# A change to a kernel

A Trainium2 kernel in raw Bass. Each change is traced through the code before it is run; then its result is given, and at the end why.

## The inputs

From the reference program:

~~~python
kernel_name = 'mk_seq_preln_d1_jaxref_r8_d9fec9'
~~~

The reference program's inputs, by name, type and shape:

~~~text
L0_attn_x: float32 [4, 1024, 128]
L0_attn_w_in: float32 [128, 128]
L0_attn_b_in: float32 [128]
L0_attn_conv_w: float32 [128, 128, 3]
L0_attn_conv_b: float32 [128]
L0_attn_A_log: float32 [128, 16]
L0_attn_D: float32 [128]
L0_attn_w_B: float32 [16, 128]
L0_attn_b_B: float32 [16]
L0_attn_w_C: float32 [16, 128]
L0_attn_b_C: float32 [16]
L0_attn_w_d1: float32 [8, 128]
L0_attn_b_d1: float32 [8]
L0_attn_w_d2: float32 [128, 8]
L0_attn_b_d2: float32 [128]
L0_attn_w_out: float32 [128, 128]
L0_attn_b_out: float32 [128]
L0_ffn_positions: int32 [128]
L0_ffn_theta: float32 [32]
L0_ffn_gamma1: float32 [128]
L0_ffn_gamma2: float32 [128]
L0_ffn_q_w: float32 [128, 1024]
L0_ffn_q_b: float32 [1024]
L0_ffn_k_w: float32 [128, 1024]
L0_ffn_k_b: float32 [1024]
L0_ffn_v_w: float32 [128, 1024]
L0_ffn_v_b: float32 [1024]
L0_ffn_o_w: float32 [1024, 128]
L0_ffn_o_b: float32 [128]
L0_ffn_router_w: float32 [128, 31]
L0_ffn_router_b: float32 [31]
L0_ffn_sh_w1: float32 [128, 128]
L0_ffn_sh_b1: float32 [128]
L0_ffn_sh_w2: float32 [128, 128]
L0_ffn_sh_b2: float32 [128]
L0_ffn_re_w1: float32 [31, 128, 128]
L0_ffn_re_b1: float32 [31, 128]
L0_ffn_re_w2: float32 [31, 128, 128]
L0_ffn_re_b2: float32 [31, 128]
~~~

## The kernel

This version passes the check below. Parts that the changes do not touch are left out, as marked.

~~~python
from contextlib import ExitStack
import numpy as np
import concourse.bass as bass
from concourse import mybir
ALU = mybir.AluOpType
ACT = mybir.ActivationFunctionType
AX_X = mybir.AxisListType.X
F32 = mybir.dt.float32
F32R = mybir.dt.float32r
BF16 = mybir.dt.bfloat16
P = 128
BATCH, SEQ, DM = 4, 1024, 128
TILES = SEQ // P
HALF = 512
HALVES = SEQ // HALF
TPH = HALF // P
STATES = 16
DT_RANK = 8
HEADS, HD = 16, 64
PAIRS = HEADS // 2
EXPERTS = 32
ROUTED = 31
TOP = 3
SLOTS = 4
SPLITS = PAIRS + 1
UNITS = EXPERTS * HALVES
HG_BUFS = 4
DOWN_LAG = 3
EPS = 1e-5
SCALE = HD ** -0.5
MASKED = -1e30
HIGHEST = 3e38
ENGINES = 5
C_B_IN, C_CONV_B, C_B_D1, C_B_D2, C_D, C_THETA, C_SIGN = range(7)
C_ALOG = 7
C_B1 = C_ALOG + STATES
C_QK = C_B1 + EXPERTS
NCOLS = C_QK + 4 * PAIRS
TWO_PI_A = 6.28125
TWO_PI_B = float(np.float32(np.round((2 * np.pi - TWO_PI_A) * 2.0 ** 17) / 2.0 ** 17))
TWO_PI_C = float(np.float32(2 * np.pi - TWO_PI_A - TWO_PI_B))
ROUNDER = float(1.5 * 2 ** 23)
PI_BELOW = 3.1415925
QUARTER = P // 4
UNITS_A = 2 * TILES
GROUPS = 2 * TILES + TILES
def unit(t):
    return t // 2, t % 2
def width(t):
    return P * (t // 2 + 1)
def cuts(t):
    w = width(t)
    return [(k, min(k + HALF, w)) for k in range(0, w, HALF)]
def group_at(t):
    return t if t < TILES else TILES + 2 * (t - TILES)
PT_STEP = (TPH - 1, TILES - 1)
PT_BLOCKS = tuple(PT_STEP[c] * (TPH - 1) + TPH * (c + 1) for c in range(HALVES))
PV_ALL = TPH + TILES
PV_FIRST = (0, TPH)
def pv_place(c, j):
    first = max(j - TPH * c, 0)
    at = PT_STEP[c] * first + j
    return slice(at, PT_STEP[c] * (TPH - 1) + j + 1, PT_STEP[c]), P * first
X_ALL = 14 * PAIRS
X_PAIR = 14
PROLOGUE_BANK = (7, 4, 5, 6)
V_AT = (9, 10)
SPREAD_AT, OUTPUT_AT = (12, 8), (14, 11)
PV_NEW_AT, PV_OLD_AT = (11, 12), (1, 3, 5, 7)
NORM_AT = (0, 1, 2, 4, 6)
SUM_SLOT = 3
HIGH_AT = {5: (0, 0), 6: (0, 1), 9: (1, 0), 10: (1, 1)}
LOW_AT = {7: 0, 8: 1}
def parts(n, slots, t):
    each = n // len(slots)
    return tuple(range(each * slots.index(t), each * (slots.index(t) + 1)))
def proj_bank(k):
    return 3 if k in (1, 3, 5) else 7
def x_at(p, kind, k, first, last):
    base = X_PAIR * p + 8
    if kind == "proj":
        return base + k + (2 if first else 0)
    if kind == "old":
        return base + (k if last else (8, 11)[k])
    if kind == "vals":
        return base + k + (10 if first else 9)
    return base + k + (2 if last else 12)
def program(nc, ins, out):
    with ExitStack() as ctx:
        def sb(name, shape, dt=F32, where=None):
            return (where or ctx).enter_context(nc.sbuf_tensor(name, shape, dt))
        def sem(name):
            return ctx.enter_context(nc.semaphore(name))
# ... lines 94 to 174 left out
        probsT = [sb(f"probsT{c}", [P, 2, PT_BLOCKS[c], P], F32, a_ctx) for c in range(HALVES)]
        least = sb("least", [P, UNITS_A], F32, a_ctx)
        row_sums = sb("row_sums", [P, UNITS_A], F32, a_ctx)
        inverse = sb("inverse", [P, UNITS_A], F32, a_ctx)
        inverse_wide = sb("inverse_wide", [P, HALF], F32, a_ctx)
        factors = sb("factors", [P, HALF], F32, a_ctx)
# ... lines 181 to 217 left out
        ps = ctx.enter_context(nc.psum_tensor("ps", [P, 8, HALF], F32))
        def banks(a, n=2):
            return ps[:, a:a + n, :].rearrange("p a n -> p (a n)")
        T_BANK = 4
        CTX_BANK, X_BANK = 6, 7
# ... lines 223 to 256 left out
        DOWN_FREE = HALVES * SLOTS
        CREDITS = [(y_stored, 16), (a_taken, 2), (v_taken, 2), (scanned, 2), (bx_ready, 1),
# ... lines 259 to 264 left out
            def __init__(self, eng, s, base=0):
                self.eng, self.s, self.base, self.n = eng, s, base, 0
            def did(self, made):
                made.then_inc(self.s, 1)
                self.n += 1
            def wait(self):
                self.eng.wait_ge(self.s, self.base + self.n)
            def link(self, made):
                self.did(made)
                self.wait()
        PARTS, V_ANGLES, V_FIRST, V_STEPS, V_OUTS, A_OUTS, A_STEPS = 3, 14, 23, 118, 6, 20, 7
        GATE_BANK = 6
        def part_end(eng, k):
            eng.sem_inc(passed, 1)
            eng.drain().then_inc(part_done, 1)
            eng.wait_ge(part_done, ENGINES * k)
            eng.sem_inc(passed, 1)
        R_CONV, R_GATED, R_BOTH, R_NEXT, R_NEXT_ALL, R_OUT = range(6)
        RSTDS = 6
        def root_at(b, k):
            return 2 + b * RSTDS + k + 1
        def both(t):
            return t.rearrange("p i d -> p (i d)")
# ... lines 288 to 296 left out
        ALL_IN = 16 * len(loads)
# ... lines 298 to 300 left out
            def load_x(i):
                sp.dma_start(xin[:, :, :], ins["x"][bass.ds(i, 1), :, :].rearrange("o (i p) d -> p (o i) d", p=P)
                             ).then_inc(x_in, 16)
# ... lines 304 to 312 left out
                def load_pair(pair, buf):
                    sp.dma_start(w_pair[buf][:, :, :], ins["w_pairs"][bass.ds(pair, 1), :, :, :].rearrange(
                        "o p s n -> p (o s) n")).then_inc(w_pair_in[buf], 16)
# ... lines 316 to 340 left out
        def pool_copy(pool, dst, src):
            return pool.tensor_scalar(dst, src, 1.0, 0.0, ALU.mult, ALU.add)
        P_STEPS = 3
        @block.gpsimd
        def _(pool):
# ... lines 346 to 360 left out
            def inverse_root(at, n, eps=EPS):
                pool.wait_ge(ms_ready, at)
                pool.sem_inc(passed, 1)
                pool.tensor_scalar(ms[:, 0:n], ms[:, 0:n], eps, None, ALU.add).then_inc(ms_plus, 1)
                pool.wait_ge(ms_plus, at)
                pool.tensor_tensor(rstd[:, 0:n], ms[:, 0:n], neg_half[:, 0:n], ALU.pow).then_inc(rstd_ready, 1)
            inverse_root(1, TILES)
            inverse_root(2, 1)
            with pool.Fori(0, BATCH) as b:
# ... lines 370 to 372 left out
                steps.link(pool.tensor_tensor(resid[:, :, :], resid[:, :, :],
                                              b_out_r.unsqueeze(1).broadcast_to((P, TILES, P)), ALU.add))
                inverse_root(root_at(b, R_CONV), 1)
                pool.sem_inc(passed, 1)
                with pool.Fori(0, STATES // 2) as r:
                    for k in range(2):
# ... lines 379 to 382 left out
                        pool.tensor_tensor(cs[:, k, :], state[:, k, :], c_rows[:, k, :], ALU.mult).then_inc(cs_ready, 1)
                inverse_root(root_at(b, R_GATED), TILES)
                part_end(pool, PARTS * b + 2)
                inverse_root(root_at(b, R_BOTH), TILES, 0.0)
                pool.wait_ge(y_stored, 16 * b + 16)
                pool.wait_ge(tok_ready, 3 * b + 2)
                pool.tensor_tensor(acc[:, :, :], xa[:, :, :], o_b_r.unsqueeze(1).broadcast_to((P, TILES, P)),
                                   ALU.add).then_inc(acc_ready, 1)
                def split_pair(s, turn_of, par, used):
                    pool.wait_ge(w_pair_in[par], 16 * (b * (SPLITS // 2 + (1 - par)) + turn_of + 1))
                    if used is not None:
                        pool.wait_ge(x_out, X_ALL * b + used)
                    pool.sem_inc(passed, 1)
                    pool_copy(pool, w_pair_high[par][:, :, :], w_pair[par][:, :, :]).then_inc(w_pair_high_ready, 1)
                    pool.wait_ge(w_pair_high_ready, SPLITS * b + s + 1)
                    pool.tensor_tensor(w_pair_low[par][:, :, :], w_pair[par][:, :, :],
                                       w_pair_high[par][:, :, :].bitcast(F32), ALU.subtract).then_inc(w_pair_split, 1)
                    pool.wait_ge(w_pair_split, SPLITS * b + s + 1)
                def widen(n, c, read):
                    pool.wait_ge(inverted, 2 * n + c + 1 + 2)
                    if read is not None:
                        pool.wait_ge(x_out, X_ALL * b + read + 1)
                    pool.sem_inc(passed, 1)
                    pool_copy(pool, inverse_wide[:, :].rearrange("p (t d) -> p t d", d=HD),
                              inverse[:, TILES * c:TILES * (c + 1)].unsqueeze(2).broadcast_to((P, TILES, HD))
                              ).then_inc(inv_ready, 1)
                    pool.wait_ge(inv_ready, 2 * n + c + 1)
# ... lines 410 to 432 left out
                def input_roots():
                    inverse_root(root_at(b, R_NEXT), TILES)
                    pool.wait_ge(rstd_ready, root_at(b, R_NEXT))
                    inverse_root(root_at(b, R_NEXT_ALL), 1)
                    pool.wait_ge(rstd_ready, root_at(b, R_NEXT_ALL))
                def step(p, par, first):
                    n = b * PAIRS + p
                    if not first:
                        widen(n - 1, 1, x_at(p, "proj", 0, False, False) - 2)
                    prepare(p + 1, 1 - par, lambda k: x_at(p, "proj", k, first, False),
                            lambda: widen(n, 0, None if first else x_at(p, "old", 0, False, False)))
                split_pair(0, 0, 0, None)
                split_pair(1, 0, 1, None)
# ... lines 446 to 449 left out
                with pool.Fori(0, PAIRS // 2 - 1) as r:
                    for k in range(2):
                        p = 2 * r + 1 + k
                        step(p, 1 - k, False)
                        split_pair(p + 2, r + 1 + k, 1 - k, x_at(p, "proj", 0, False, False))
                n = b * PAIRS + PAIRS - 1
                widen(n - 1, 1, x_at(PAIRS - 1, "old", 0, False, True) - 2)
# ... lines 457 to 459 left out
                part_end(pool, PARTS * b + 3)
                inverse_root(root_at(b, R_OUT), TILES)
                pool.wait_ge(ms_ready, root_at(b, R_OUT))
                steps.link(pool.tensor_tensor(both(resid[:, :, :]), both(resid[:, :, :]), both(acc[:, :, :]), ALU.add))
                pool.wait_ge(tok_ready, 3 * b + 4)
# ... lines 465 to 480 left out
        def _(act):
# ... lines 482 to 487 left out
            def input_projection(at, normed):
                act.wait_ge(v_norm, normed)
                for c in range(2):
                    act.wait_ge(a_out, at + c + 1)
                    act.activation(xnT_m[:, c * HALF:(c + 1) * HALF], ps[:, c, :], ACT.Identity, bias=x_shift[:, :],
                                   scale=x_scale[:, :]).then_inc(a_taken, 1)
                for c in range(2):
                    act.wait_ge(a_out, at + 2 + c + 1)
                    act.activation(hpad[:, 1 + c * HALF:1 + (c + 1) * HALF], ps[:, c, :], ACT.Identity,
                                   bias=cols[:, C_B_IN:C_B_IN + 1]).then_inc(a_taken, 1)
            input_projection(0, 1)
            with act.Fori(0, BATCH) as b:
                def take(k, n, dst, func, bias=0.0, scale=1.0):
                    act.wait_ge(a_out, b * A_OUTS + k + 1)
                    act.activation(dst, ps[0:n, k % 2, :], func, bias=bias, scale=scale).then_inc(a_taken, 1)
                def col(c, n=P):
                    return cols[0:n, c:c + 1]
# ... lines 505 to 546 left out
                def high(n, par, k, h):
                    own = slice(HD * h, HD * h + HD)
                    act.wait_ge(roped_ready, 4 * n + 2 * k + 2 + 2)
                    act.activation((q_split, k_high)[k][par][h][own, :], roped[own, k, :], ACT.Copy,
                                   scale=(-SCALE, 1.0)[k]).then_inc(high_a, 1)
                def exponentials(n, t):
                    act.wait_ge(least_ready, UNITS_A * n + t + 1)
                    if t in (0, TILES):
                        act.wait_ge(inverted, 2 * n + t // TILES + 1)
                    act.activation(probs[:, t % 2, 0:width(t)], banks(2 * (t % 2))[:, 0:width(t)], ACT.Exp,
                                   bias=least[:, t:t + 1], scale=-1.0, accum_out=row_sums[:, t:t + 1]).then_inc(e_done, 1)
                def keep_turned(n, t):
                    i, h = unit(t)
                    c, first = divmod(i, TPH)
                    for k, (k0, k1) in enumerate(cuts(t)):
                        g = group_at(t) + k
                        act.wait_ge(t_out, GROUPS * n + g + 1)
                        act.wait_ge(pv_out, PV_ALL * n + (TPH, PV_ALL)[c])
                        at = PT_STEP[c] * first
                        dst = probsT[c][:, h, at + k0 // P:at + k1 // P, :].rearrange("p j q -> p (j q)")
                        act.activation(dst, ps[:, T_BANK + g % 2, 0:k1 - k0], ACT.Copy).then_inc(t_taken, 1)
                def keep_factors(n, c, x):
                    act.wait_ge(x_out, X_ALL * b + x + 1)
                    act.wait_ge(ctx_ready, 2 * n + c + 1)
                    act.activation(factors[:, :], ps[:, X_BANK, :], ACT.Copy).then_inc(x_taken, 1)
                def step(p, par, first, last):
                    n = b * PAIRS + p
                    for t in range(UNITS_A):
                        exponentials(n, t)
                        if t == SPREAD_AT[1] and not first:
                            keep_factors(n - 1, 1, x_at(p, "old", 0, first, last))
                        if t == SPREAD_AT[0]:
                            keep_factors(n, 0, x_at(p, "own", 0, first, last))
                        if t in HIGH_AT and not last:
                            high(n + 1, 1 - par, *HIGH_AT[t])
                        if t > 0:
                            keep_turned(n, t - 1)
                        elif not first:
                            keep_turned(n - 1, UNITS_A - 1)
                for k in range(2):
                    for h in range(2):
# ... lines 588 to 592 left out
                step(PAIRS - 1, 1, False, True)
                keep_turned(b * PAIRS + PAIRS - 1, UNITS_A - 1)
                keep_factors(b * PAIRS + PAIRS - 1, 1, X_ALL - 2)
                part_end(act, PARTS * b + 3)
# ... lines 597 to 603 left out
                def gelu(e, c):
                    k = HALVES * (b * EXPERTS + e) + c
                    act.wait_ge(hid_out, k + 1)
                    act.wait_ge(hg_ready, k + 1)
                    act.sem_inc(passed, 1)
                    act.activation(hid[:, c, :], ps[:, c, :], ACT.Gelu,
                                   bias=cols[:, bass.ds(C_B1 + e, 1)]).then_inc(hid_ready, 1)
                def high_of_hg(e, buf, c):
                    k = HALVES * (b * EXPERTS + e) + c
                    act.wait_ge(hg_ready, k + 1 + 2)
                    act.wait_ge(down_done, k + 1 + DOWN_FREE - HG_BUFS)
                    act.activation(hg_high[:, buf, :], hg[:, buf, :], ACT.Copy).then_inc(hg_high_ready, 1)
# ... lines 616 to 638 left out
        def _(dve):
            dve.wait_ge(first_in, 16 * len(first_loads))
            su = Steps(dve, v_setup)
            def slink(made):
                su.did(made)
                dve.wait_ge(v_setup, su.n)
# ... lines 645 to 665 left out
            def root(at, made):
                made.then_inc(ms_ready, 1)
                dve.wait_ge(rstd_ready, at)
            def moments(src, n):
                for i in range(n):
                    st.did(dve.bn_stats(stats[:, i, :], src(i)))
                st.wait()
                dve.sem_inc(passed, 1)
                for i in range(n):
                    st.did(dve.bn_aggr(mv[:, i, :], stats[:, i, :]))
                st.wait()
            def mean_squares(at):
                st.link(dve.tensor_tensor(ms[:, :], mv[:, :, 0], mv[:, :, 0], ALU.mult))
                root(at, dve.tensor_tensor(ms[:, :], ms[:, :], mv[:, :, 1], ALU.add))
            def normed(dst, src, last):
                for i in range(TILES):
                    made = dve.tensor_scalar(dst[:, i, :], src(i), mv[:, i, 0:1], rstd[:, i:i + 1],
                                             ALU.subtract, ALU.mult)
                    last(i, made)
            def signal_last(s):
                return lambda i, made: made.then_inc(s, 1) if i == TILES - 1 else None
            def input_norm(phase, i, at, made_before, bank):
                if phase == 0:
                    dve.wait_ge(x_in, 16 * i + 16)
                    moments(lambda t: xin[:, t, :], TILES)
                    dve.tensor_copy(ms[:, :], mv[:, :, 1]).then_inc(ms_ready, 1)
                elif phase == 1:
                    dve.wait_ge(rstd_ready, at)
                    normed(x0, lambda t: xin[:, t, :], signal_last(tok_ready))
                    dve.wait_ge(tok_ready, made_before + 1)
                elif phase == 2:
                    for c in range(2):
                        st.did(dve.bn_stats(stats[:, c, :], both(x0[:, TPH * c:TPH * (c + 1), :])))
                    st.wait()
                    dve.sem_inc(passed, 1)
                    st.link(dve.bn_aggr(mv[:, 0, :], stats[:, 0:2, :].rearrange("p a b -> p (a b)")))
                    st.link(dve.tensor_copy(partial[:, 0:1], mv[:, 0, 0:1]))
                    dve.scalar_tensor_tensor(partial[:, 1:2], mv[:, 0, 0:1], mv[:, 0, 0:1], mv[:, 0, 1:2], ALU.mult,
                                             ALU.add).then_inc(partial_ready, 1)
                elif phase == 3:
                    dve.wait_ge(global_sum, i + 1)
                    st.link(dve.tensor_copy(glob[:, 0:2], ps[:, bank, 0:2]))
                    st.link(dve.tensor_scalar(glob[:, 2:3], glob[:, 0:1], glob[:, 0:1], -1.0, ALU.mult, ALU.mult))
                    dve.tensor_tensor(ms[:, 0:1], glob[:, 1:2], glob[:, 2:3], ALU.add).then_inc(ms_ready, 1)
                else:
                    dve.wait_ge(rstd_ready, at + 1)
                    st.did(dve.tensor_copy(x_scale[:, :], rstd[:, 0:1]))
                    dve.tensor_scalar(x_shift[:, :], glob[:, 0:1], rstd[:, 0:1], -1.0, ALU.mult, ALU.mult
                                      ).then_inc(v_norm, 1)
            st = Steps(dve, v_step)
            for phase in range(len(NORM_AT)):
                input_norm(phase, 0, 1, 0, 2)
            assert st.n == V_FIRST, st.n
            with dve.Fori(0, BATCH) as b:
# ... lines 720 to 725 left out
                st.link(dve.bn_aggr(mv[:, 0, :], stats[:, 0:2, :].rearrange("p a b -> p (a b)")))
                root(root_at(b, R_CONV), dve.tensor_copy(ms[:, 0:1], mv[:, 0, 1:2]))
                dve.tensor_scalar(nmb[:, 0:1], mv[:, 0, 0:1], rstd[:, 0:1], -1.0, ALU.mult, ALU.mult).then_inc(v_norm, 1)
                def three_parts(dst, src, high, rest, mid, last):
                    st.link(dve.tensor_copy(high, src))
                    st.did(dve.tensor_copy(dst[:, :, 0, :], high))
                    st.link(dve.tensor_tensor(rest, src, high, ALU.subtract))
                    st.link(dve.tensor_copy(mid, rest))
                    st.did(dve.tensor_copy(dst[:, :, 1, :], mid))
                    last(dve.tensor_tensor(dst[:, :, 2, :], rest, mid, ALU.subtract))
                dve.wait_ge(bc_out, b + 1)
                st.link(dve.tensor_tensor(bc_tok[:, :, :], ps[:, 4, 0:TILES * 2 * STATES].rearrange("p (i n) -> p i n", i=TILES),
# ... lines 738 to 744 left out
                def drive(n, k):
                    dve.wait_ge(b_bcast, n + 1)
                    dve.wait_ge(scanned, n + 1)
                    dve.tensor_tensor(bx[:, k, :], du[:, :], banks(2), ALU.mult).then_inc(bx_ready, 1)
                def scan(n, k):
                    dve.wait_ge(bx_ready, n + 2)
                    dve.wait_ge(decay_ready, n + 1)
                    dve.wait_ge(cs_ready, n + 1)
                    dve.tensor_tensor_scan(state[:, k, :], banks(0), bx[:, k, :], 0.0, ALU.mult, ALU.add
                                           ).then_inc(scanned, 1)
                drive(b * STATES, 0)
                with dve.Fori(0, STATES // 2 - 1) as r:
                    for k in range(2):
                        n = b * STATES + 2 * r + k
                        drive(n + 1, 1 - k)
                        scan(n, k)
                drive(b * STATES + STATES - 1, 1)
                scan(b * STATES + STATES - 2, 0)
                scan(b * STATES + STATES - 1, 1)
                dve.wait_ge(cs_used, STATES * b + STATES + 2)
                dve.tensor_tensor(hc[:, :], banks(6), gate[:, :], ALU.mult).then_inc(yg_ready, 1)
                dve.wait_ge(v_out, V_OUTS * b + 2)
                g_ps = lambda i: ps[:, 2 + i // TPH, (i % TPH) * P:(i % TPH + 1) * P]
                moments(g_ps, TILES)
                root(root_at(b, R_GATED), dve.tensor_copy(ms[:, :], mv[:, :, 1]))
                normed(g_tok, g_ps, lambda i, made: made.then_inc(v_taken, 1) if i % TPH == TPH - 1 else None)
                for c in range(2):
                    dve.wait_ge(v_out, V_OUTS * b + 3 + c)
                    dve.wait_ge(p_step, P_STEPS * b + 2)
                    part = both(resid[:, TPH * c:TPH * (c + 1), :])
                    dve.tensor_tensor(part, part, ps[:, 2 + c, :], ALU.add).then_inc(v_taken, 1)
                part_end(dve, PARTS * b + 2)
                moments(lambda i: resid[:, i, :], TILES)
                root(root_at(b, R_BOTH), dve.tensor_scalar(ms[:, :], mv[:, :, 1], 1.0 + EPS, EPS * EPS, ALU.mult, ALU.add))
                for i in range(TILES):
                    st.did(dve.tensor_scalar(xa[:, i, :], resid[:, i, :], mv[:, i, 0:1], rstd[:, i:i + 1],
                                             ALU.subtract, ALU.mult))
                st.wait()
                made = dve.tensor_tensor(xa[:, :, :], xa[:, :, :], gamma1_r.unsqueeze(1).broadcast_to((P, TILES, P)),
                                         ALU.mult)
                made.then_inc(tok_ready, 1)
                dve.wait_ge(xn_high_ready, b + 1)
                dve.tensor_tensor(xn_low[:, :], xnT[:, :], xn_high[:, :].bitcast(F32), ALU.subtract).then_inc(xn_split, 1)
                def turned_of(n, s, x, k, bank):
                    j, c = 2 * (k // 4) + k % 2, k // 2 % 2
                    sl = slice(c * HALF, (c + 1) * HALF)
                    dve.wait_ge(x_out, X_ALL * b + x + 1)
                    dve.wait_ge(roped_ready, 4 * n + k // 2 + 1)
                    dve.scalar_tensor_tensor(turned[:, k % 2, k // 2 % 2, :], ps[:, bank, :],
                                             cols[:, bass.ds(C_QK + 4 * s + j, 1)], (cos_t, sin_t)[k % 2][:, sl],
                                             ALU.add, ALU.mult).then_inc(x_taken, 1)
                def values(s, par, x, c, bank):
                    dve.wait_ge(x_out, X_ALL * b + x + 1)
                    dve.tensor_tensor(
                        vals[par][:, TPH * c:TPH * (c + 1), :, :].rearrange("p i h d -> p i (h d)"),
                        ps[:, bank, :].rearrange("p (i n) -> p i n", i=TPH),
                        v_b[:, bass.ds(P * s, P)].unsqueeze(1).broadcast_to((P, TPH, P)), ALU.add
                        ).then_inc(x_taken, 1)
                def low(n, par, h):
                    own, other = slice(HD * h, HD * h + HD), slice(HD - HD * h, P - HD * h)
                    dve.wait_ge(high_a, 4 * n + h + 1 + 4)
                    dve.scalar_tensor_tensor(q_split[par][h][other, :], roped[own, 0, :], -SCALE,
                                             q_split[par][h][own, :].bitcast(F32), ALU.mult, ALU.subtract
                                             ).then_inc(low_d, 1)
                def smallest(n, t):
                    bank = 2 * (t % 2)
                    dve.wait_ge(s_out, UNITS_A * n + t + 1)
                    if t < TILES:
                        scores = ps[:, bank, 0:width(t)]
                        dve.sem_inc(passed, 1)
                        dve.tensor_tensor_reduce(scores, scores, row_masks[:, HALF - width(t):HALF], 1.0, HIGHEST,
                                                 ALU.add, ALU.min, least[:, t:t + 1]).then_inc(least_ready, 1)
                    else:
                        scores = banks(bank)[:, 0:width(t)]
                        own = scores[:, width(t) - P:width(t)]
                        dve.tensor_tensor(own, own, row_masks[:, HALF - P:HALF], ALU.add).then_inc(s_masked, 1)
                        dve.wait_ge(s_masked, TILES * n + t - TILES + 1)
                        dve.tensor_reduce(least[:, t:t + 1], scores, AX_X, ALU.min).then_inc(least_ready, 1)
                def invert(n, c):
                    dve.wait_ge(e_done, UNITS_A * n + TILES * (c + 1) + 2)
                    dve.reciprocal(inverse[:, TILES * c:TILES * (c + 1)], row_sums[:, TILES * c:TILES * (c + 1)]
                                   ).then_inc(inverted, 1)
                def scale(n, c, x):
                    dve.wait_ge(x_taken, X_ALL * b + x + 1)
                    dve.wait_ge(pv_out, PV_ALL * n + (TPH, PV_ALL)[c] + PV_ALL)
                    dve.tensor_tensor(ctxT[:, :], ps[:, CTX_BANK, :], factors[:, :], ALU.mult).then_inc(ctx_ready, 1)
                def add_output(c, x):
                    dve.wait_ge(x_out, X_ALL * b + x + 1)
                    dve.wait_ge(x_taken, X_ALL * b + x)
                    dve.wait_ge(acc_ready, b + 1)
                    part = both(acc[:, TPH * c:TPH * (c + 1), :])
                    dve.tensor_tensor(part, part, ps[:, X_BANK, :], ALU.add).then_inc(x_taken, 1)
                def step(p, par, first, last):
                    n = b * PAIRS + p
                    def at(kind, k):
                        return x_at(p, kind, k, first, last)
                    for t in range(UNITS_A):
                        if t < 8 and not last:
                            turned_of(n + 1, p + 1, at("proj", t), t, proj_bank(t))
                        if t == SPREAD_AT[1] + 1 and not first:
                            scale(n - 1, 1, at("old", 0))
                        if t == OUTPUT_AT[1] and not first:
                            add_output(1, at("old", 1))
                        if t in V_AT and not last:
                            values(p + 1, 1 - par, at("vals", V_AT.index(t)), V_AT.index(t), X_BANK)
                        if t == SPREAD_AT[0] + 1:
                            scale(n, 0, at("own", 0))
                        if t == OUTPUT_AT[0]:
                            add_output(0, at("own", 1))
                        if t in LOW_AT and not last:
                            low(n + 1, 1 - par, LOW_AT[t])
                        if t == 1 and not first:
                            invert(n - 1, 1)
                        if t == TILES + 1:
                            invert(n, 0)
                        if last and t in NORM_AT:
                            input_norm(NORM_AT.index(t), b + 1, root_at(b, R_NEXT), 3 * b + 2, 1)
                        if t + 2 < UNITS_A:
                            smallest(n, t + 2)
                        elif not last:
                            smallest(n + 1, t + 2 - UNITS_A)
                for k in range(8):
                    turned_of(b * PAIRS, 0, k, k, PROLOGUE_BANK[k % 4])
                for c in range(2):
                    values(0, 0, 8 + c, c, PROLOGUE_BANK[(8 + c) % 4])
                for h in range(2):
                    low(b * PAIRS, 0, h)
                for t in range(2):
                    smallest(b * PAIRS, t)
                step(0, 0, True, False)
                with dve.Fori(0, PAIRS // 2 - 1) as r:
                    for k in range(2):
                        step(2 * r + 1 + k, 1 - k, False, False)
                step(PAIRS - 1, 1, False, True)
                invert(b * PAIRS + PAIRS - 1, 1)
                scale(b * PAIRS + PAIRS - 1, 1, X_ALL - 2)
                add_output(1, X_ALL - 1)
                dve.wait_ge(x_taken, X_ALL * (b + 1))
                part_end(dve, PARTS * b + 3)
                moments(lambda i: acc[:, i, :], TILES)
                mean_squares(root_at(b, R_OUT))
                for i in range(TILES):
                    made = dve.scalar_tensor_tensor(an[:, i, :], acc[:, i, :], rstd[:, i:i + 1], gamma2_r, ALU.mult, ALU.mult)
                made.then_inc(tok_ready, 1)
                dve.wait_ge(a_step, A_STEPS * b + 7)
                dve.tensor_tensor(an_low[:, :], anT[:, :], an_high[:, :].bitcast(F32), ALU.subtract).then_inc(an_split, 1)
                wide = (P, TILES, ROUTED)
                dve.wait_ge(router_out, b + 1)
                st.link(dve.tensor_tensor(logits[:, :, :], ps[:, 6, 0:TILES * EXPERTS].rearrange("p (i e) -> p i e", i=TILES),
                                          router_b[:, :].unsqueeze(1).broadcast_to((P, TILES, EXPERTS)), ALU.add))
                st.did(dve.memset(aff[:, :, ROUTED:EXPERTS], 0.0))
                st.link(dve.tensor_reduce(red[:, 0, :], logits[:, :, 0:ROUTED], AX_X, ALU.max))
                dve.tensor_tensor(logits[:, :, 0:ROUTED], logits[:, :, 0:ROUTED],
                                  red[:, 0, :].unsqueeze(2).broadcast_to(wide), ALU.subtract).then_inc(aff_asked, 1)
                dve.wait_ge(aff_ready, b + 1)
                st.link(dve.tensor_reduce(red[:, 1, :], aff[:, :, 0:ROUTED], AX_X, ALU.add))
                st.link(dve.reciprocal(red[:, 0, :], red[:, 1, :]))
                st.link(dve.tensor_tensor(aff[:, :, 0:ROUTED], aff[:, :, 0:ROUTED],
                                          red[:, 0, :].unsqueeze(2).broadcast_to(wide), ALU.mult))
                full = (P, TILES, EXPERTS)
                dve.sem_inc(passed, 1)
                for i in range(TILES):
                    st.did(dve.max(big8[:, i, :], aff[:, i, 0:ROUTED]))
                st.wait()
                third = big8[:, :, TOP - 1:TOP].broadcast_to(full)
                st.did(dve.tensor_tensor(above[:, :, :], aff[:, :, :], third, ALU.is_gt))
                st.link(dve.tensor_tensor(equal[:, :, :], aff[:, :, :], third, ALU.is_equal))
                st.did(dve.tensor_reduce(red[:, 1, :], above[:, :, :], AX_X, ALU.add))
                st.link(dve.tensor_tensor_scan(both(struck[:, :, :]), resets[:, :], both(equal[:, :, :]), 0.0,
                                               ALU.mult, ALU.add))
                st.link(dve.tensor_tensor(struck[:, :, :], struck[:, :, :], red[:, 1, :].unsqueeze(2).broadcast_to(full),
                                          ALU.add))
                st.link(dve.scalar_tensor_tensor(both(struck[:, :, :]), both(struck[:, :, :]), TOP + 0.5,
                                                 both(equal[:, :, :]), ALU.is_lt, ALU.mult))
                st.link(dve.tensor_tensor(struck[:, :, :], struck[:, :, :], above[:, :, :], ALU.add))
                st.link(dve.tensor_tensor(struck[:, :, :], struck[:, :, :], aff[:, :, :], ALU.mult))
                st.link(dve.memset(struck[:, :, ROUTED:EXPERTS], 1.0))
                three_parts(gates, struck[:, :, :], g_high[:, :, :], g_rest[:, :, :], g_mid[:, :, :],
                            lambda made: made.then_inc(gates_ready, 1))
                assert st.n == V_STEPS, st.n
                def gated(e, buf, c):
                    k = HALVES * (b * EXPERTS + e) + c
                    dve.wait_ge(hid_ready, k + 3)
                    dve.wait_ge(gate_out, k + 1)
                    dve.wait_ge(hg_low_ready, k + 1)
                    dve.tensor_tensor(hg[:, buf, :], hid[:, c, :], ps[:, 2 + c, :], ALU.mult).then_inc(hg_ready, 1)
                def low_of_hg(e, buf, c):
                    k = HALVES * (b * EXPERTS + e) + c
                    dve.wait_ge(hg_high_ready, k + 1)
                    dve.tensor_tensor(hg_low[:, buf, :], hg[:, buf, :], hg_high[:, buf, :].bitcast(F32), ALU.subtract
                                      ).then_inc(hg_low_ready, 1)
                gated(0, 0, 0)
                with dve.Fori(0, EXPERTS // 2 - 1) as r:
                    for u in range(HG_BUFS):
                        gated(2 * r + (u + 1) // 2, (u + 1) % HG_BUFS, (u + 1) % 2)
                        low_of_hg(2 * r + u // 2, u, u % 2)
                for u in range(HG_BUFS):
                    if u < HG_BUFS - 1:
                        gated(EXPERTS - 2 + (u + 1) // 2, u + 1, (u + 1) % 2)
                    low_of_hg(EXPERTS - 2 + u // 2, u, u % 2)
                for c in range(2):
                    dve.wait_ge(v_out, V_OUTS * b + 5 + c)
                    dve.wait_ge(resid_ready, b + 1)
                    sl = slice(TPH * c, TPH * (c + 1))
                    dve.tensor_tensor(both(acc[:, sl, :]), both(resid[:, sl, :]), ps[:, 2 + c, :], ALU.add
                                      ).then_inc(v_taken, 1)
                part_end(dve, PARTS * b + 4)
        @block.tensor
        def _(pe):
            part_end(pe, 1)
            def global_sums(i, bank):
                pe.wait_ge(partial_ready, i + 1)
                pe.matmul(ps[:, bank, 0:2], mean_of[:, :], partial[:, :], start=True, stop=True).then_inc(global_sum, 1)
            def turn(src, bank, n=P):
                for i in range(TPH):
                    made = pe.transpose(ps[0:n, bank, i * P:(i + 1) * P], src(i), ident[:, :])
                return made
            def cut(t, c, shift=0):
                return t[:, c * HALF + shift:(c + 1) * HALF + shift]
            def parts_product(o, w_high, w_low, x_high, x_low, first, last):
                pe.matmul(o, w_high, x_high, start=first, stop=False, skip_group_check=True)
                pe.matmul(o, w_high, x_low, start=False, stop=False, skip_group_check=True)
                return pe.matmul(o, w_low, x_high, start=False, stop=last, skip_group_check=True)
            def input_projection(at, made):
                pe.wait_ge(tok_ready, made)
                for c in range(2):
                    pe.wait_ge(a_taken, at + c + 1)
                    turn(lambda i: x0[:, TPH * c + i, :], c).then_inc(a_out, 1)
                pe.wait_ge(a_taken, at + 2 + 2)
                for c in range(2):
                    pe.matmul(ps[:, c, :], w_in[:, :], cut(xnT_m, c), start=True, stop=True).then_inc(a_out, 1)
            global_sums(0, 2)
            input_projection(0, 1)
            with pe.Fori(0, BATCH) as b:
                def a_bank(k):
                    pe.wait_ge(a_taken, b * A_OUTS + k + 1)
                def v_bank(k):
                    pe.wait_ge(v_taken, b * V_OUTS + k + 1)
                def halves(k, n, lhs, rhs, taps=1):
                    for c in range(2):
                        a_bank(k + c)
                        for t in range(taps):
                            made = pe.matmul(ps[0:n, c, :], lhs(t), rhs(c, t), start=(t == 0), stop=(t == taps - 1))
                        made.then_inc(a_out, 1)
# ... lines 989 to 1006 left out
                def broadcast_b(i):
                    pe.wait_ge(bx_ready, b * STATES + i + 1)
                    for c in range(2):
                        made = pe.matmul(ps[:, 2 + c, :], fold[:, bass.ds(i, 1)].broadcast_to((96, P)),
                                         cut(bc3, c), start=True, stop=True)
                    made.then_inc(b_bcast, 1)
                def broadcast_c(i):
                    pe.wait_ge(c_taken, b * STATES + i + 1)
                    for c in range(2):
                        made = pe.matmul(ps[:, 4 + c, :], fold[:, bass.ds(STATES + i, 1)].broadcast_to((96, P)),
                                         cut(bc3, c), start=True, stop=True)
                    made.then_inc(c_bcast, 1)
                def add_state(i, k):
                    pe.wait_ge(cs_ready, b * STATES + i + 3)
                    for c in range(2):
                        made = pe.matmul(ps[:, 6 + c, :], ident[:, :], cut(cs[:, k, :], c), start=False, stop=False,
                                         skip_group_check=True)
                    made.then_inc(cs_used, 1)
# ... lines 1025 to 1039 left out
                    add_state(i, i % 2)
                pe.wait_ge(yg_ready, b + 1)
                for c in range(2):
                    v_bank(c)
                    turn(lambda i: hc[:, (TPH * c + i) * P:(TPH * c + i + 1) * P], 2 + c).then_inc(v_out, 1)
                for c in range(2):
                    pe.wait_ge(v_taken, b * V_OUTS + c + 1 + 2)
                    a_bank(12 + c)
                    turn(lambda i: g_tok[:, TPH * c + i, :], c).then_inc(a_out, 1)
                for c in range(2):
                    pe.wait_ge(a_taken, b * A_OUTS + 12 + c + 1 + 2)
                    v_bank(2 + c)
                    for i in range(TPH):
                        made = pe.matmul(ps[:, 2 + c, i * P:(i + 1) * P], gT[:, (TPH * c + i) * P:(TPH * c + i + 1) * P],
                                         w_out[:, :], start=True, stop=True)
                    made.then_inc(v_out, 1)
                part_end(pe, PARTS * b + 2)
                pe.wait_ge(tok_ready, 3 * b + 2)
                for c in range(2):
                    a_bank(14 + c)
                    turn(lambda i: xa[:, TPH * c + i, :], c).then_inc(a_out, 1)
                pe.wait_ge(xn_split, b + 1)
                def bank_free(x):
                    pe.wait_ge(x_taken, X_ALL * b + x)
                def project(k, par, bank):
                    j, c = 2 * (k // 4) + k % 2, k // 2 % 2
                    parts_product(ps[:, bank, :], w_pair_high[par][:, j, :], w_pair_low[par][:, j, :],
                                  cut(xn_high, c), cut(xn_low, c), True, True).then_inc(x_out, 1)
                def values(s, c, bank):
                    for i in range(TPH):
                        at = TPH * c + i
                        made = pe.matmul(ps[:, bank, i * P:(i + 1) * P], xnT[:, at * P:(at + 1) * P],
                                         v_w[:, bass.ds(P * s, P)], start=True, stop=True)
                    made.then_inc(x_out, 1)
                def scores(n, par, t):
                    i, h = unit(t)
                    if t == 0:
                        pe.wait_ge(high_a, 4 * n + 4 + 4)
                        pe.wait_ge(high_p, 2 * n + 2 + 2)
                        pe.wait_ge(low_d, 2 * n + 2 + 2)
                        pe.wait_ge(low_p, 2 * n + 2 + 2)
                    pe.wait_ge(e_done, UNITS_A * n + t + 1)
                    q = q_split[par][h][:, i * P:(i + 1) * P]
                    for k, (k0, k1) in enumerate(cuts(t)):
                        o = ps[:, 2 * (t % 2) + k, 0:k1 - k0]
                        pe.matmul(o, q, k_high[par][h][:, k0:k1], start=True, stop=False)
                        made = pe.matmul(o, q, k_low[par][h][:, k0:k1], start=False, stop=True)
                    made.then_inc(s_out, 1)
                def turn_probs(n, t):
                    pe.wait_ge(e_done, UNITS_A * n + t + 1 + 2)
                    for k, (k0, k1) in enumerate(cuts(t)):
                        g = group_at(t) + k
                        pe.wait_ge(t_taken, GROUPS * n + g + 1)
                        for at in range(k0, k1, P):
                            made = pe.transpose(ps[:, T_BANK + g % 2, at - k0:at - k0 + P], probs[:, t % 2, at:at + P],
                                                ident[:, :])
                        made.then_inc(t_out, 1)
                def weigh_values(n, par, c, js):
                    if 0 in js:
                        pe.wait_ge(t_taken, GROUPS * n + (TILES, GROUPS)[c] + 2)
                        pe.wait_ge(ctx_ready, 2 * n + c + 1)
                    for j in js:
                        place, at = pv_place(c, j)
                        for g in range(2):
                            made = pe.matmul(ps[HD * g:HD * (g + 1), CTX_BANK, at:HALF].rearrange("p (i q) -> p i q", q=P),
                                             vals[par][:, j, g, :], probsT[c][:, g, place, :], start=(j == 0),
                                             stop=(j == TPH * (c + 1) - 1), skip_group_check=True)
                        made.then_inc(pv_out, 1)
                def spread_inverses(n, c):
                    pe.wait_ge(inv_ready, 2 * n + c + 1)
                    for i in range(TPH):
                        made = pe.transpose(ps[:, X_BANK, i * P:(i + 1) * P], inverse_wide[:, i * P:(i + 1) * P],
                                            ident[:, :])
                    made.then_inc(x_out, 1)
                def output(n, p, c):
                    pe.wait_ge(ctx_ready, 2 * n + c + 1 + 1)
                    for i in range(TPH):
                        made = pe.matmul(ps[:, X_BANK, i * P:(i + 1) * P], ctxT[:, i * P:(i + 1) * P],
                                         o_w[:, bass.ds(p, 1), :].rearrange("p o n -> p (o n)"), start=True, stop=True)
                    made.then_inc(x_out, 1)
                def step(p, par, first, last):
                    n = b * PAIRS + p
                    def at(kind, k):
                        return x_at(p, kind, k, first, last)
                    for t in range(UNITS_A):
                        if t < 8 and not last:
                            if t == 0:
                                pe.wait_ge(w_pair_split, SPLITS * b + p + 2)
                            bank_free(at("proj", t) - (1 if 0 < t < 7 else 0))
                            project(t, 1 - par, proj_bank(t))
                        if t == SPREAD_AT[1] and not first:
                            bank_free(at("old", 0))
                            spread_inverses(n - 1, 1)
                        if t == OUTPUT_AT[1] and not first:
                            bank_free(at("old", 1))
                            output(n - 1, p - 1, 1)
                        if t in V_AT and not last:
                            bank_free(at("vals", V_AT.index(t)))
                            values(p + 1, V_AT.index(t), X_BANK)
                        if t == SPREAD_AT[0]:
                            bank_free(at("own", 0))
                            spread_inverses(n, 0)
                        if t == OUTPUT_AT[0]:
                            bank_free(at("own", 1))
                            output(n, p, 0)
                        if t in PV_OLD_AT and not first:
                            weigh_values(n - 1, 1 - par, 1, parts(TILES, PV_OLD_AT, t))
                        if t in PV_NEW_AT:
                            weigh_values(n, par, 0, parts(TPH, PV_NEW_AT, t))
                        if t > 0:
                            turn_probs(n, t - 1)
                        elif not first:
                            turn_probs(n - 1, UNITS_A - 1)
                        if last and t == SUM_SLOT:
                            global_sums(b + 1, 1)
                        if t + 2 < UNITS_A:
                            scores(n, par, t + 2)
                        elif not last:
                            scores(n + 1, 1 - par, t + 2 - UNITS_A)
                pe.wait_ge(w_pair_split, SPLITS * b + 1)
                for x in range(10):
                    if x >= 4:
                        bank_free(x - 3)
                    if x < 8:
                        project(x, 0, PROLOGUE_BANK[x % 4])
                    else:
                        values(0, x - 8, PROLOGUE_BANK[x % 4])
                for t in range(2):
                    scores(b * PAIRS, 0, t)
                step(0, 0, True, False)
                with pe.Fori(0, PAIRS // 2 - 1) as r:
                    for k in range(2):
                        step(2 * r + 1 + k, 1 - k, False, False)
                step(PAIRS - 1, 1, False, True)
                n = b * PAIRS + PAIRS - 1
                turn_probs(n, UNITS_A - 1)
                weigh_values(n, 1, 1, tuple(range(TILES)))
                bank_free(X_ALL - 2)
                spread_inverses(n, 1)
                bank_free(X_ALL - 1)
                output(n, PAIRS - 1, 1)
                part_end(pe, PARTS * b + 3)
                pe.wait_ge(tok_ready, 3 * b + 4)
                for c in range(2):
                    a_bank(16 + c)
                    turn(lambda i: an[:, TPH * c + i, :], c).then_inc(a_out, 1)
                pe.wait_ge(a_taken, b * A_OUTS + 18 + 2)
                for i in range(TILES):
                    made = pe.matmul(ps[:, 6, i * EXPERTS:(i + 1) * EXPERTS], anT[:, i * P:(i + 1) * P], w_router[:, :],
                                     start=True, stop=True)
                made.then_inc(router_out, 1)
                input_projection(b * A_OUTS + 18, 3 * b + 3)
                def hidden(e, slot, c):
                    k = HALVES * (b * EXPERTS + e) + c
                    if c == 0:
                        pe.wait_ge(w12_split, b * EXPERTS + e + 1)
                    pe.wait_ge(hid_ready, k + 1)
                    parts_product(ps[:, c, :], w12_high[slot][:, 0, :], w12_low[slot][:, 0, :], cut(an_high, c),
                                  cut(an_low, c), True, True).then_inc(hid_out, 1)
                def gate_row(e, c):
                    k = HALVES * (b * EXPERTS + e) + c
                    pe.wait_ge(hg_ready, k + 1)
                    pe.matmul(ps[:, 2 + c, :], fold[:, bass.ds(e, 1)].broadcast_to((96, P)), cut(g3, c), start=True,
                              stop=True).then_inc(gate_out, 1)
                def up(e, slot, c):
                    hidden(e, slot, c)
                    gate_row(e, c)
                def down(e, slot, c):
                    k = HALVES * (b * EXPERTS + e) + c
                    buf = (HALVES * slot + c) % HG_BUFS
                    pe.wait_ge(hg_low_ready, k + 1 + HG_BUFS)
                    parts_product(ps[:, 4 + c, :], w12_high[slot][:, 1, :], w12_low[slot][:, 1, :], hg_high[:, buf, :],
                                  hg_low[:, buf, :], False, False).then_inc(down_done, 1)
                pe.wait_ge(an_split, b + 1)
                pe.wait_ge(a_taken, b * A_OUTS + 22 + 2)
                for c in range(HALVES):
                    hidden(0, 0, c)
                pe.wait_ge(gates_ready, b + 1)
                for c in range(2):
                    a_bank(22 + c)
                    turn(lambda i: gates[:, TPH * c + i, :, :].rearrange("p a e -> p (a e)"), GATE_BANK + c, 96
                         ).then_inc(a_out, 1)
                pe.wait_ge(g3_ready, HALVES * (b + 1))
                for c in range(HALVES):
                    gate_row(0, c)
                for k in range(HALVES, DOWN_LAG):
                    up(k // HALVES, k // HALVES, k % HALVES)
                pe.wait_ge(a_taken, b * A_OUTS + 24 + 2)
                for c in range(2):
                    pe.matmul(ps[:, 4 + c, :], b2_all[:, :], gT32[:, c * HALF:(c + 1) * HALF], start=True,
                              stop=False, skip_group_check=True)
                with pe.Fori(0, EXPERTS // SLOTS - 1) as r:
                    for i in range(HALVES * SLOTS):
                        ahead = i + DOWN_LAG
                        up(SLOTS * r + ahead // HALVES, ahead // HALVES % SLOTS, ahead % HALVES)
                        down(SLOTS * r + i // HALVES, i // HALVES, i % HALVES)
                for i in range(HALVES * SLOTS):
                    ahead = i + DOWN_LAG
                    if ahead < HALVES * SLOTS:
                        up(EXPERTS - SLOTS + ahead // HALVES, ahead // HALVES, ahead % HALVES)
                    down(EXPERTS - SLOTS + i // HALVES, i // HALVES, i % HALVES)
                for c in range(2):
                    pe.wait_ge(moe_taken, 2 * b + c + 1)
                    v_bank(4 + c)
                    turn(lambda i: moeT[:, (TPH * c + i) * P:(TPH * c + i + 1) * P], 2 + c).then_inc(v_out, 1)
                part_end(pe, PARTS * b + 4)
def constants():
    eye = np.eye(P, dtype=np.float32)
    q, k = np.arange(P)[:, None], np.arange(P)[None, :]
    masks = np.stack([np.where(k > q, MASKED, 0.0), np.where(k < q, MASKED, 0.0)], 1).astype(np.float32)
    fold = (np.arange(96)[:, None] % 32 == np.arange(32)[None, :]).astype(np.float32)
    quarters = np.zeros((P, 4, HD), np.float32)
    for g in range(4):
        quarters[QUARTER * g, g, :] = 1.0
    resets = (np.arange(TILES * EXPERTS) % EXPERTS != 0).astype(np.float32)[None]
    return dict(c_ident=eye, c_quarters=quarters, c_masks=masks, c_fold=fold,
                c_pos=np.arange(SEQ, dtype=np.float32)[None], c_resets=resets)
def kernel(**inputs):
# ... lines 1258 to 1266 left out
    cols[:, C_THETA] = np.tile(f["theta"], P // f["theta"].shape[0])
# ... lines 1268 to 1296 left out
    ins = {k[3:]: nc.dram_tensor(k, v.shape, mybir.dt.from_np(v.dtype), kind="ExternalInput").ap()
           for k, v in arrays.items()}
    out = nc.dram_tensor("out_0", (BATCH, SEQ, DM), F32, kind="ExternalOutput").ap()
# ... lines 1300 to 1303 left out
~~~

## The check

Each version is built for the chip and then run in the instruction-level simulator with its race detector on. The run must end, and the outputs must be finite and agree with the reference within bounds. A version can fail by a data race, a semaphore race, a deadlock, NaN or inf, wrong values, a read of memory that it has not written, or a refusal by the build. The simulator fills memory that was never written with NaN and refuses most reads of bytes that still belong to an earlier tile. The race detector takes semaphore waits and drains, with what follows from them, as order. Queue order serves between TensorE's matmuls and transposes, except in the row-tile case below; on another engine it does not order a compute instruction's write after an earlier compute instruction's read, whatever the distance. It also counts as data races, when nothing orders them, two engines on one PSUM bank and 32-partition quadrant, reads included; two matmuls from different row tiles of one tiling mode into one bank and quadrant; and two Pool instructions in which different Q7 cores both read or both write the same 16 partitions, the cores being counted from each operand's start partition. A wait on an engine's compute instruction covers its earlier compute instructions. Most reads of SBUF or PSUM bytes last written under another tensor's name are refused, padding included.

## Change 1, to the kernel above

~~~diff
--- before.py
+++ after.py
@@ -839,6 +839,12 @@
                     def at(kind, k):
                         return x_at(p, kind, k, first, last)
                     for t in range(UNITS_A):
+                        if last and t in NORM_AT:
+                            input_norm(NORM_AT.index(t), b + 1, root_at(b, R_NEXT), 3 * b + 2, 1)
+                        if t + 2 < UNITS_A:
+                            smallest(n, t + 2)
+                        elif not last:
+                            smallest(n + 1, t + 2 - UNITS_A)
                         if t < 8 and not last:
                             turned_of(n + 1, p + 1, at("proj", t), t, proj_bank(t))
                         if t == SPREAD_AT[1] + 1 and not first:
@@ -857,12 +863,6 @@
                             invert(n - 1, 1)
                         if t == TILES + 1:
                             invert(n, 0)
-                        if last and t in NORM_AT:
-                            input_norm(NORM_AT.index(t), b + 1, root_at(b, R_NEXT), 3 * b + 2, 1)
-                        if t + 2 < UNITS_A:
-                            smallest(n, t + 2)
-                        elif not last:
-                            smallest(n + 1, t + 2 - UNITS_A)
                 for k in range(8):
                     turned_of(b * PAIRS, 0, k, k, PROLOGUE_BANK[k % 4])
                 for c in range(2):
@@ -1122,6 +1122,16 @@
                     def at(kind, k):
                         return x_at(p, kind, k, first, last)
                     for t in range(UNITS_A):
+                        if t > 0:
+                            turn_probs(n, t - 1)
+                        elif not first:
+                            turn_probs(n - 1, UNITS_A - 1)
+                        if t + 2 < UNITS_A:
+                            if t == 7 and not last:
+                                bank_free(at("proj", 6))
+                            scores(n, par, t + 2)
+                        elif not last:
+                            scores(n + 1, 1 - par, t + 2 - UNITS_A)
                         if t < 8 and not last:
                             if t == 0:
                                 pe.wait_ge(w_pair_split, SPLITS * b + p + 2)
@@ -1146,16 +1156,8 @@
                             weigh_values(n - 1, 1 - par, 1, parts(TILES, PV_OLD_AT, t))
                         if t in PV_NEW_AT:
                             weigh_values(n, par, 0, parts(TPH, PV_NEW_AT, t))
-                        if t > 0:
-                            turn_probs(n, t - 1)
-                        elif not first:
-                            turn_probs(n - 1, UNITS_A - 1)
                         if last and t == SUM_SLOT:
                             global_sums(b + 1, 1)
-                        if t + 2 < UNITS_A:
-                            scores(n, par, t + 2)
-                        elif not last:
-                            scores(n + 1, 1 - par, t + 2 - UNITS_A)
                 pe.wait_ge(w_pair_split, SPLITS * b + 1)
                 for x in range(10):
                     if x >= 4:
~~~

### Trace

1. The diff, hunk by hunk.
- DVE `step`, addition: `input_norm` (last pair, slots 0, 1, 2, 4, 6) and `smallest` go to the slot's head. They touch ms, mv, rstd, bank 1, score banks 0-3, ms_ready, rstd_ready, s_out and least_ready.
- DVE `step`, removal: the same calls leave the slot's end, after `turned_of`, `scale`, `add_output`, `values`, `low` and `invert`.
- PE `step`, addition: `turn_probs` (banks 4, 5) and `scores` (banks 0-3) go to the head, with `bank_free(at("proj", 6))` at t == 7.
- PE `step`, removal: the same calls leave the end; `global_sums` stays there.

2. Does scores(n, 9), now ahead of project(7), overwrite an unread projection? It writes banks 2 and 3, and `proj_bank` puts k = 1, 3, 5 in bank 3. For p = 1, base is 22 and proj 6 is 28. The added wait asks for x_taken of 28, so items 0 to 27, proj 5 included, are taken. DVE takes proj 5 in slot 5, before smallest(n, 9) in slot 7. Bank 3 closes without a cycle.

3. Can project(1) hit bank 3 while ACT reads unit 15 of the previous pair? Slot 0 runs `turn_probs(n - 1, 15)`, which waits for e_done 16(n-1)+18. With the two credits implied by `+ 1 + 2`, exponential 15 is over. For the first pair, bank 3 has no unit before unit 9. The prologue leaves values in bank 4 (x = 9). The first turn_probs into bank 4 is in slot 1, after slot 0's `bank_free(10)`. Both close.

4. Do the context chains still advance? Slot 8: PE scores(10) needs exp(8), which ACT issues before `keep_factors`; the spread follows on PE. Slot 9: DVE smallest(11), then `scale`, which waits on ACT's slot 8 copy. Slot 11: output waits for ctx_ready from slot 9 and the value reads of slots 9 and 10. Slots 12 to 14 repeat this with own 0 and own 1. No wait points to a later slot. Slot 14's scores(n+1, 0) needs low_d from slots 7 and 8 and high_a from slots 5 to 10. Pool's `prepare` is partly left out, but its visible widen(n, 0) needs only invert(n, 0) of slot 9.

5. Is bank 1 safe in the last pair? global_sums writes it in slot 3 and phase 3 reads it in slot 4. scores(8), PE slot 6, waits for exp(6), hence smallest(6), which still follows phase 3 on DVE. Phase 3's copy is also linked before that. Closed.

6. What moved across `input_norm` in slot 1 of the last pair? Before, `if t == 1 and not first: invert(n - 1, 1)` ran ahead of phase 1. Now phase 1 runs first: `dve.wait_ge(rstd_ready, at)`. For b = 0, at is root_at(0, 3) = 2+0+3+1 = 6. Setup gives two increments, R_CONV, R_GATED and R_BOTH give three more: 5. The sixth is Pool's `inverse_root` for R_NEXT.

7. Where is Pool then? After its loop it runs `widen(n - 1, 1, ...)` with n = 7. Its first line waits for inverted 2*6+1+1+2 = 16. The credit is 2: exponentials(0, 8) asks for 2 before any inversion can happen, and the offset is +2. So 14 real inversions are needed, two for each of pairs 0 to 6. The fourteenth is invert(6, 1), which DVE issues in slot 1 of pair 7. Only 13 exist when DVE reaches phase 1.

8. Could Pool compute the root earlier? The call of `input_roots` is in a left-out line. Yet `inverse_root(root_at(b, R_NEXT), TILES)` needs ms_ready 6, raised by phase 0 in slot 0 of pair 7. The loop body before that widen is printed for pairs 1 to 6, with no such call beyond `prepare`, and Pool must finish it first. A call before or inside that loop would wait for pair 7 while pair 7 needs Pool's later preparations. So the root follows widen(6, 1).

9. The cycle: DVE phase 1 waits for Pool's rstd_ready; Pool waits in widen for inverted; invert(6, 1) stands behind phase 1 on DVE's in-order queue. No other engine raises either semaphore. smallest(7, 3) is behind it too, so ACT and PE stop as well.

10. Weighing: steps 2 to 5 give no race before this point. Pairs 0 to 6 have no `input_norm`, so they proceed. In pair 7 of the first batch the stop is certain on every schedule. The forecast is a deadlock between DVE and Pool.

Verdict before the run: it deadlocks (chance of passing: 3 in 100).

### Result

The version deadlocked.

~~~text
DeadlockException: Deadlock detected!
simulate(): machine quiescent with 35 timeline(s) still parked — deadlock:
  core 0 I-153: parked on SemWait { wait: SyncWait { sync_type: semaphore, id: 101, ant_name: Some("part_done"), wait_mode: sem_ge_reg, wait_value: None, wait_reg: Some("SP_tmp_150") }, receive_overhead_ns: 0 }
  core 0 I-1959: parked on SemWait { wait: SyncWait { sync_type: semaphore, id: 149, ant_name: Some("least_ready"), wait_mode: sem_ge_reg, wait_value: None, wait_reg: Some("Activation_tmp_1956") }, receive_overhead_ns: 8 }
  core 0 I-3627: parked on SemWait { wait: SyncWait { sync_type: semaphore, id: 113, ant_name: Some("rstd_ready"), wait_mode: sem_ge_reg, wait_value: None, wait_reg: Some("DVE_tmp_3624") }, receive_overhead_ns: 7 }
[cut]
~~~

## Trying a fix

Steps 6 to 9 found this fault: DVE I-3627 is parked on rstd_ready, and Activation I-1959 on least_ready follows from it; the list is cut before Pool's wait. A repair can issue invert(n - 1, 1) ahead of phase 1; moving that one call keeps the new slot order.

~~~diff
--- before.py
+++ after.py
@@ -840,4 +840,6 @@
                         return x_at(p, kind, k, first, last)
                     for t in range(UNITS_A):
+                        if t == 1 and not first:
+                            invert(n - 1, 1)
                         if last and t in NORM_AT:
                             input_norm(NORM_AT.index(t), b + 1, root_at(b, R_NEXT), 3 * b + 2, 1)
@@ -860,6 +862,4 @@
                         if t in LOW_AT and not last:
                             low(n + 1, 1 - par, LOW_AT[t])
-                        if t == 1 and not first:
-                            invert(n - 1, 1)
                         if t == TILES + 1:
                             invert(n, 0)
~~~

invert(6, 1) needs only exponential 15 of pair 6, which ACT finishes before pair 7, so Pool leaves widen and can compute the root. The earlier write of inverse stays ordered after Pool's last read of those columns through the spread, keep_factors and scale of the previous step. invert(n, 0) in slot 9 follows every norm phase. The remaining risk is a bank race or a wait in left-out Pool lines that the deadlock hid; the printed chains show none. Chance of passing: 88 in 100.

The patched version passed the check.

The pass confirms that `invert(n - 1, 1)` ahead of phase 1 ends the deadlock and hid no second fault; no chip ran the patched version. It cures the fault and keeps the move except in slot 1 of every pair but the first, where `smallest(n, 3)` now follows the inversion's wait on `e_done`. Moving only phase 1 back behind the inversion would also serve, untested here.

## Why change 1 failed

On one engine's queue, a blocking wait may not stand ahead of an increment that the answering engine needs first. The rule comes from the code's waits and from the Trainium skill's page "PSUM — Partial Sum Buffer", which states that the ScalarE, VectorE and GpSimdE queues are strict FIFO. Before the change, `invert` ran ahead of `input_norm` in slot 1. A chip would hang on the same semaphores (not run).

The trace in hindsight. The forecast was right. Steps 6 and 7 decided it, and step 9 closed the cycle and foretold the Activation stall. Step 4 says too much where it has `widen(n, 0)` need only `invert(n, 0)`: in every pair but the first it also waits on `x_out` for the spread of slot 8. That spread comes earlier, so the step's conclusion stands. Step 8 rested partly on left-out lines, the `input_roots` call and `prepare`, but reasoned from the printed loop for pairs 1 to 6. The pass of the patched version, which differs from the failing one only in the place of `invert(n - 1, 1)`, supports that reasoning. It also bears out, for the simulator, the conclusions of steps 2 to 5 on bank 3, bank 4, bank 1 and the context chains.

To carry over. When calls are reordered inside one engine's slot, check for each blocking wait that now stands ahead of calls it used to follow whether the engine that must answer it first needs an increment from one of those calls, and do so for the special first and last trips too.
